# A change to a kernel

A Trainium2 kernel in raw Bass. Each change is traced through the code before it is run; then its result is given, and at the end why.

## The inputs

From the reference program:

~~~python
kernel_name = 'mk_sandwich_d1_jaxref_r8_e04fa8'
_drawn_inputs = setup_inputs
def setup_inputs(seed: int=0):
    np.random.seed(seed)
    _w = jnp.asarray
    def _L0_attn_setup():
        import jax, jax.numpy as jnp
        import numpy as np
        DIM = 256
        HIDDEN = 256
        HEADS = 4
        HD = HIDDEN // HEADS
        EPS = 1e-06
        BATCH = 4
        SEQ = 256
        key = jax.random.key(seed)
        k0, k1, k2, k3 = jax.random.split(key, 4)
        s = 0.02
        x = jax.random.normal(k0, (BATCH, SEQ, DIM), dtype=jnp.float32)
        W_in = jax.random.normal(k1, (HIDDEN, DIM), dtype=jnp.float32) * s
        W_gate = jax.random.normal(k2, (4 * HIDDEN, HIDDEN), dtype=jnp.float32) * s
        b_gate = jnp.zeros((4 * HIDDEN,), dtype=jnp.float32)
        rms_w = jnp.ones((HD,), dtype=jnp.float32)
        W_out = jax.random.normal(k3, (DIM, HIDDEN), dtype=jnp.float32) * s
        return {'x': x, 'W_in': W_in, 'W_gate': W_gate, 'b_gate': b_gate, 'rms_w': rms_w, 'W_out': W_out}
    _L0_attn_in = _L0_attn_setup()
    def _L0_ffn_setup():
        import jax, jax.numpy as jnp
        import numpy as np
        ALPHA = 1.702
        LIMIT = 7.0
        TOP_K = 4
        B, S, H = (1, 128, 256)
        E, D = (16, 256)
        key = jax.random.key(seed)
        ks = jax.random.split(key, 7)
        s = 0.02
        return {'hidden_states': jax.random.normal(ks[0], (B, S, H), dtype=jnp.float32), 'router_weight': jax.random.normal(ks[1], (E, H), dtype=jnp.float32) * s, 'router_bias': jax.random.normal(ks[2], (E,), dtype=jnp.float32) * s, 'gate_up_proj': jax.random.normal(ks[3], (E, H, 2 * D), dtype=jnp.float32) * s, 'gate_up_proj_bias': jax.random.normal(ks[4], (E, 2 * D), dtype=jnp.float32) * s, 'down_proj': jax.random.normal(ks[5], (E, D, H), dtype=jnp.float32) * s, 'down_proj_bias': jax.random.normal(ks[6], (E, H), dtype=jnp.float32) * s}
    _L0_ffn_in = _L0_ffn_setup()
    _d = {'L0_attn_x': _L0_attn_in['x'], 'L0_attn_W_in': _L0_attn_in['W_in'], 'L0_attn_W_gate': _L0_attn_in['W_gate'], 'L0_attn_b_gate': _L0_attn_in['b_gate'], 'L0_attn_rms_w': _L0_attn_in['rms_w'], 'L0_attn_W_out': _L0_attn_in['W_out'], 'L0_ffn_router_weight': _L0_ffn_in['router_weight'], 'L0_ffn_router_bias': _L0_ffn_in['router_bias'], 'L0_ffn_gate_up_proj': _L0_ffn_in['gate_up_proj'], 'L0_ffn_gate_up_proj_bias': _L0_ffn_in['gate_up_proj_bias'], 'L0_ffn_down_proj': _L0_ffn_in['down_proj'], 'L0_ffn_down_proj_bias': _L0_ffn_in['down_proj_bias']}
    _x0 = _d['L0_attn_x']
    _d['L0_attn_x'] = jax.random.normal(jax.random.fold_in(jax.random.key(seed), 1), (16, 256, 256), dtype=_x0.dtype)
    del _x0
    return _d
def setup_inputs(seed=0):
    import zlib
    import numpy as np
    out = dict(_drawn_inputs(seed))
    spreads = {'L0_attn_b_gate': (0.0, 0.1), 'L0_attn_rms_w': (1.0, 0.2)}
    factors = {}
    for name, (base, spread) in spreads.items():
        noise = np.random.default_rng([zlib.crc32(name.encode()), seed]).standard_normal(out[name].shape)
        drawn = base * np.exp(spread * noise) if base else spread * noise
        out[name] = jnp.asarray(drawn.astype(out[name].dtype))
    for name, factor in factors.items():
        out[name] = (out[name] * factor).astype(out[name].dtype)
    return out
~~~

## The kernel

This version passes the check below. Parts that the changes do not touch are left out, as marked.

~~~python
# ... lines 1 to 6 stand in the diff
TOKENS = BATCH * SEQ
HEADS, HD = 4, 64
PAIRS = 2
KT = DIM // P
BLK = 512
BT = BLK // P
NBLK = TOKENS // BLK
NTILE = TOKENS // P
GATES = 4 * DIM
CHUNKS = GATES // P
E, TOPK, FF = 16, 4, 256
ROW = DIM + 2 * E
REGION = TOKENS + P
# ... lines 20 to 30 stand in the diff
PART = 1024
PARTS_GU, PARTS_DN = E * KT * 2 * FF // PART, E * KT * DIM // PART
PARTS = PARTS_GU + PARTS_DN
LATE = 6
AHEAD = 3
EARLY_SPLIT = 8
X_BITS, A_BITS = 11, 9
PER_TURN = 96
C_IDENT, C_HALF, C_IOTA, C_BASE, C_DEST, C_SEL = 0, 128, 130, 146, 162, 178
# ... lines 40 to 47 stand in the diff
    c = np.zeros((P, C_LEN), np.float32)
    p = np.arange(P)
    c[:, C_IDENT:C_IDENT + P] = np.eye(P)
    c[:, C_HALF:C_HALF + 2] = (p[:, None] // HD) == np.arange(2)
    c[:, C_IOTA:C_IOTA + E] = np.arange(E)
    c[:, C_BASE:C_BASE + E] = np.arange(E) * REGION
    c[:, C_DEST:C_DEST + BT * TOPK] = (TOPK * (P * np.arange(BT)[None, :, None] + p[:, None, None])
                                       + np.arange(TOPK)).reshape(P, -1)
    for j in range(BT):
        for q in range(PAIRS):
            for half in range(2):
                lo = C_SEL + (j * PAIRS + q) * P + half * HD
# ... lines 60 to 67 stand in the diff
    for e in range(E):
        for part in range(3):
            b[32 * part + e, B_PICK + e * P:B_PICK + (e + 1) * P] = 1.0
    return c, b
class Link:
    def __init__(self, eng, sem):
        self.eng, self.sem, self.n, self.turn = eng, sem, 0, 0
    def __call__(self, ins, apart=False):
        ins.then_inc(self.sem, 1)
        self.n += 1
        self.eng.wait_ge(self.sem, self.n + self.turn)
        if apart:
            self.eng.nop(nofuse=True)
    def send(self, ins):
        ins.then_inc(self.sem, 1)
        self.n += 1
        return self.n + self.turn
    def wait(self, count):
        self.eng.wait_ge(self.sem, count)
    def start(self, i, per):
        self.turn, self.per, self.first = i * per, per, self.n
    def stop(self, turns):
        assert self.n - self.first == self.per, (self.n - self.first, self.per)
        self.n, self.turn = self.first + self.per * turns, 0
def build(nc, x, w_in, w_gate, b_gate, rms_w, w_out, w_router, b_router, w_gu, b_gu, w_dn, b_dn,
          cst, cstb, out):
    f32, bf16, f16 = mybir.dt.float32, mybir.dt.bfloat16, mybir.dt.float16
    i32, u32 = mybir.dt.int32, mybir.dt.uint32
# ... lines 96 to 98 left out
    ds = bass.ds
    ctx = ExitStack()
    with ctx:
        def sb(name, shape, dt=f32):
            return ctx.enter_context(nc.sbuf_tensor(name, shape, dt))
# ... lines 104 to 110 stand in the diff
        KB = sb("KB", [P, B_LEN], bf16)
        Wd = sb("Wd", [P, NTILE, E])
        bias_gu = sb("bias_gu", [P, 2 * FF], bf16)
        Bdn = sb("Bdn", [E, DIM])
        tab_row = sb("tab_row", [1, TILES], i32)
        tab_e = sb("tab_e", [1, TILES], i32)
        tab_pad = sb("tab_pad", [1, E], i32)
        small = sb("small", [P, 1024])
        arena = sb("arena", [P, 11552])
        PS = ctx.enter_context(nc.psum_tensor("PS", [P, 8, 512], f32))
        W16 = W[:, :].bitcast(f16)
        KBf = W[:, 0:B_LEN]
        ident = K[:, C_IDENT:C_IDENT + P]
        triB, oneB = KB[:, B_TRI:B_TRI + P], KB[:, B_ONE:B_ONE + P]
        at = [0]
        def cut(n, parts=P):
            lo = at[0]
            at[0] += n
            assert at[0] <= 11552
            return arena[0:parts, lo:lo + n]
        WcT = cut(KT * GATES).rearrange("p (k g) -> p k g", k=KT)
        WoT = cut(PAIRS * DIM).rearrange("p (k g) -> p k g", k=PAIRS)
        WrT = cut(KT * E).rearrange("p (k g) -> p k g", k=KT)
        xn = cut(BT * DIM).rearrange("p (j d) -> p j d", j=BT)
        xT = cut(KT * BLK).rearrange("p (k t) -> p k t", k=KT)
        stage = at[0]
        g_o = [cut(PAIRS * BLK).rearrange("p (k t) -> p k t", k=PAIRS) for _ in range(2)]
        cell = [cut(PAIRS * BLK).rearrange("p (k t) -> p k t", k=PAIRS) for _ in range(2)]
        WgT = arena[:, stage:stage + KT * GATES].rearrange("p (k g) -> p k g", k=KT)
        WiT = arena[:, stage + KT * GATES:stage + KT * GATES + KT * DIM].rearrange("p (k g) -> p k g", k=KT)
# ... lines 141 to 143 left out
        bias_src = arena[:, stage - KT * BLK - BT * DIM:stage - KT * BLK - BT * DIM + 2 * FF]
        spread = [arena[:, stage - KT * BLK - BT * DIM + 2 * FF + n * P:
                        stage - KT * BLK - BT * DIM + 2 * FF + (n + 1) * P] for n in range(2)]
        bias_rest = arena[:, stage + 2 * PART:stage + 3 * PART]
# ... lines 148 to 166 stand in the diff
        yz = [cut(BT * DIM).rearrange("p (j d) -> p j d", j=BT) for _ in range(2)]
        zin = [W[:, n * PART:(n + 1) * PART].rearrange("p (k d) -> p k d", k=TOPK) for n in range(ZIN)]
        zs = [W[:, n * PART:(n + 1) * PART].rearrange("p (u k d) -> p u k d", u=2, k=2)
              for n in range(ZIN, ZIN + ZIN // 2)]
        sat = [0]
        def tiny(n, dt=f32, parts=P):
            lo = sat[0]
            sat[0] += n
            assert sat[0] <= 1024
            v = small[0:parts, lo:lo + n]
            return v if dt == f32 else v.bitcast(dt)
        bG = tiny(CHUNKS)
        rmsw = tiny(1)
        bR = tiny(E)
        mv1 = tiny(NTILE * 2).rearrange("p (j s) -> p j s", s=2)
        r1 = tiny(NTILE)
        nv, na, nb_, ny = tiny(NTILE), tiny(NTILE), tiny(NTILE), tiny(NTILE)
        st2 = tiny(BT * 6).rearrange("p (j s) -> p j s", s=6)
        mv2 = tiny(BT * 2).rearrange("p (j s) -> p j s", s=2)
        mv3 = tiny(BT * 2).rearrange("p (j s) -> p j s", s=2)
        mr1 = tiny(NTILE)
        rs = tiny(BT + BT * HEADS)
        r2, mr2, mr3 = tiny(BT), tiny(BT), tiny(BT)
        rT = tiny(P, parts=BT * HEADS)
        top = tiny(BT * 8).rearrange("p (j s) -> p j s", s=8)
        topi = tiny(BT * 8, u32).rearrange("p (j s) -> p j s", s=8)
        logit = tiny(BT * E).rearrange("p (j s) -> p j s", s=E)
        topf = tiny(BT * TOPK).rearrange("p (j s) -> p j s", s=TOPK)
        wexp = tiny(BT * TOPK).rearrange("p (j s) -> p j s", s=TOPK)
        wsum = tiny(BT)
        dest = tiny(BT * TOPK).rearrange("p (j s) -> p j s", s=TOPK)
        slotf = tiny(BT * TOPK).rearrange("p (j s) -> p j s", s=TOPK)
        slot = [tiny(BT * TOPK, i32) for _ in range(2)]
        nt_col, dl_col, end_col = [tiny(1, parts=E) for _ in range(3)]
        cnt_i = tiny(1, i32, parts=E)
        ssq = tiny(PARTS)
# ... lines 203 to 209 stand in the diff
        chosen = sb("chosen", [P, BT, E], bf16)
        before = sb("before", [P, E], bf16)
        mstep = sb("mstep", [P, E])
        ended = xT[0:E, 0, 0:TILES]
        rowf = xT[0:1, 1, 0:TILES]
        s_const, s_w, s_moe, s_gate = sem("s_const"), sem("s_w"), sem("s_moe"), sem("s_gate")
        s_last = sem("s_last")
        s_late, squared, peak_ready, peak_mm = sem("s_late"), sem("squared"), sem("peak_ready"), sem("peak_mm")
        scale_ready, high_done, low_done = sem("scale_ready"), sem("high_done"), sem("low_done")
        s_x = [sem(f"s_x{b}") for b in range(2)]
        bias_zero, bias_in, bias_done = sem("bias_zero"), sem("bias_in"), sem("bias_done")
# ... lines 221 to 233 left out
        rows_sent = [sem(f"rows_sent{b}") for b in range(2)]
        rows_free = sem("rows_free")
        v_link = sem("v_link")
# ... lines 237 to 247 stand in the diff
        zz_ready, zz_free = sem("zz_ready"), sem("zz_free")
        sT_mm, sT_ready = sem("sT_mm"), sem("sT_ready")
        rz_ready, yz_ready, yo_ready = sem("rz_ready"), sem("yz_ready"), sem("yo_ready")
# ... lines 251 to 267 left out
        def experts(eng, first, n):
            _, values = nc.values_load_multi_w_load_instructions(
                tab_e[0:1, ds(first, n)], engines=[eng], min_val=0, max_val=E - 1,
                skip_runtime_bounds_check_because="the table holds counts, capped at the last expert")
            return values
        def tiles(step, name=None):
            known = []
            for j in range(TILES + 3):
                if name and j + 2 >= len(known) and len(known) < TILES:
                    known += experts(name, len(known), min(HELD, TILES - len(known)))
                if name:
                    step(j, known[j] if j < TILES else None, known[j - 3] if j >= 3 else None)
                else:
                    step(j)
        def source(c):
            return W[:, ds((c + AHEAD) * PART, PART)]
        def halves(c, down):
            both = W16[:, ds(c * (2 * PART), 2 * PART)].rearrange("p (e h x) -> p h e x", e=2 if down else 1, h=2)
# ... lines 286 to 289 left out
        def _(sp):
            sp.sem_inc(rows_free, 2)
            sp.sem_inc(low_done, AHEAD)
            sp.sem_inc(squared, 1)
            sp.sem_inc(zz_free, ZIN // 2)
            sp.sem_inc(y2_ready, 2)
            sp.sem_inc(yz_ready, 2)
            def load_x(b):
                sp.dma_start(X[:, BT * b:BT * (b + 1), :], x_v[:, BT * b:BT * (b + 1), :]).then_inc(s_x[b % 2], 16)
            sp.dma_start(WiT, w_in).then_inc(s_gate, 16)
            sp.dma_start(WgT, w_gate).then_inc(s_gate, 16)
            load_x(0)
            sp.dma_start(K[:, :], cst).then_inc(s_const, 16)
            load_x(1)
            sp.dma_start(KBf, cstb).then_inc(s_const, 16)
            sp.dma_start(WoT, w_out).then_inc(s_w, 16)
            sp.dma_start(WrT, w_router).then_inc(s_w, 16)
            sp.dma_start(bG, b_gate).then_inc(s_w, 16)
            sp.dma_start(rmsw, rms_w).then_inc(s_w, 16)
            sp.dma_start(bR, b_router).then_inc(s_w, 16)
            for b in range(2, NBLK):
                sp.wait_ge(s_x[b % 2], 16 * (b // 2))
                load_x(b)
            sp.dma_start(Bdn[:, :], b_dn).then_inc(s_moe, 16)
            sp.wait_ge(kb_ready, 1)
            def load_weights(lo, hi, done):
                w, first = (w_gu, 0) if lo < PARTS_GU else (w_dn, PARTS_GU)
                sp.dma_start(W[:, (lo + AHEAD) * PART:(hi + AHEAD) * PART],
                             w[:, (lo - first) * PART:(hi - first) * PART]).then_inc(done, 16)
            for c in range(0, PARTS - LATE, 2):
                load_weights(c, c + 2, s_moe)
            sp.wait_ge(bias_zero, 1)
            for part in range(3):
                sp.dma_start(bias_src[32 * part:32 * part + E, :], b_gu).then_inc(bias_in, 16)
            sp.wait_ge(y_mm, NBLK)
            for c in range(PARTS - LATE, PARTS - 2, 2):
                load_weights(c, c + 2, s_late)
            sp.wait_ge(log_mm, NBLK)
            load_weights(PARTS - 2, PARTS, s_last)
            sp.wait_ge(tab_ready, 1)
            pad = K[:, C_PAD:C_PAD + ROW]
            for e in range(E):
                first = sp.value_load(tab_pad[0:1, e:e + 1], min_val=e * REGION, max_val=e * REGION + TOKENS)
                sp.dma_start(routed[ds(first, P), :], pad).then_inc(pad_sent, 16)
            sp.dma_start(routed[PAD0:PAD0 + P, :], pad).then_inc(pad_sent, 16)
            sp.wait_ge(pad_sent, 16 * (E + 1))
            for b in range(2):
# ... lines 337 to 347 stand in the diff
            z_v = expert_out[0:ZROWS, :].rearrange("(n p k) d -> n p k d", p=P, k=TOPK)
            def load_z(n, u):
                sp.dma_start(zin[u], z_v[ds(n, 1), :, :, :].rearrange("n p k d -> (n p) k d")).then_inc(z_in[u], 16)
            for u in range(ZIN):
                load_z(u, u)
            with sp.Fori(1, NTILE // ZIN) as i:
                for u in range(ZIN):
                    sp.wait_ge(zs_ready, ZIN * i + (u + 1 - ZIN))
                    load_z(ZIN * i + u, u)
            sp.wait_ge(out_sent, 16 * NBLK)
        @block.tensor
        def _(pe):
            mm = nc.tensor.matmul
            pe.wait_ge(s_gate, 16 * 2)
            for n in range(2):
                for m in range(KT):
                    for k in range(KT):
                        last = mm(PS[:, 2 * n + m, :], WiT[:, k, m * P:(m + 1) * P],
                                  WgT[:, k, n * 512:(n + 1) * 512], start=(k == 0), stop=(k == KT - 1))
                    last.then_inc(wc_mm, 1)
            def transposes_x(t):
                pe.wait_ge(xn_ready, t + 1)
                for k in range(KT):
                    for j in range(BT):
                        last = nc.tensor.transpose(PS[:, k, j * P:(j + 1) * P], xn[:, j, k * P:(k + 1) * P], ident)
# ... lines 373 to 389 left out
            def rms_transpose(t):
                pe.wait_ge(rms_ready, t + 1)
                nc.tensor.transpose(PS[0:BT * HEADS, 6, P:2 * P], rs[:, BT:BT + BT * HEADS], ident).then_inc(rT_mm, 1)
# ... lines 393 to 435 left out
            def peaks(which):
                pe.wait_ge(peak_ready, which + 1)
                nc.tensor.transpose(PS[:, 2, which * P:(which + 1) * P], spread[which], ident).then_inc(peak_mm, 1)
# ... lines 439 to 462 left out
            pe.wait_ge(s_const, 32)
# ... lines 464 to 470 left out
            mm(PS[0:E, 1, 0:1], before[:, :], KB[:, B_ONE:B_ONE + 1], start=True, stop=True).then_inc(cnt_mm, 1)
            pe.wait_ge(nt_ready, 1)
            mm(PS[0:E, 2, 0:1], K[0:E, C_TRI16:C_TRI16 + E], nt_col, start=True, stop=True).then_inc(end_mm, 1)
            pe.wait_ge(cmp_ready, 1)
            mm(PS[0:1, 3, 0:TILES], K[0:E, C_TRI16 + E - 1:C_TRI16 + E], ended, start=True, stop=True)
            mm(PS[0:1, 4, 0:TILES], dl_col, ended, start=True, stop=True).then_inc(tab_mm, 1)
            pe.wait_ge(tab_ready, 1)
            peaks(1)
            pe.wait_ge(bias_done, 1)
            pe.wait_ge(low_done, PARTS + AHEAD)
            def tile_transposes(j):
                pe.wait_ge(xg_in[j % UN], 16 * (j // UN + 1))
# ... lines 483 to 486 left out
            def gate_up(j, e):
# ... lines 488 to 497 left out
                last.then_inc(gu_mm, 1)
            def act_transposes(j):
                pe.wait_ge(act_ready, j + 1)
# ... lines 501 to 504 left out
            def down(j, e):
                pe.wait_ge(y2_ready, j + 1)
# ... lines 507 to 510 left out
                for k in range(KT):
                    hi, lo = [w[:, h * PART // 2 + k * DIM:h * PART // 2 + (k + 1) * DIM] for h in range(2)]
                    mm(acc, ah[j % 2][:, k, :], hi, start=(k == 0), stop=False)
                    mm(acc, ah[j % 2][:, k, :], lo, start=False, stop=False)
                    last = mm(acc, al[j % 2][:, k, :], hi, start=False, stop=(k == KT - 1))
                last.then_inc(y2_mm, 1)
            def tile_step(j, new, old):
                if j == 0:
                    tile_transposes(0)
                if j + 1 < TILES:
                    tile_transposes(j + 1)
                if j >= 2 and j - 2 < TILES:
                    act_transposes(j - 2)
                if j >= 3:
                    down(j - 3, old)
                if j < TILES:
                    gate_up(j, new)
            tiles(tile_step, mybir.EngineType.PE)
            def transpose_weights(g, b):
                pe.wait_ge(ws_ready, g + 1)
                for u in range(BT):
                    last = nc.tensor.transpose(PS[0:E, b, u * P:(u + 1) * P], ws[b][:, u, :], ident)
                last.then_inc(sT_mm, 1)
            def combine(g, b, more=True):
                pe.wait_ge(sT_ready, g + 1)
                pe.wait_ge(yz_ready, g + 1)
                for h in range(2):
                    for u in range(2):
                        mm(PS[:, 2 + 2 * b + h, u * DIM:(u + 1) * DIM], sT[b][:, (2 * h + u) * P:(2 * h + u + 1) * P],
                           Bdn[:, :], start=(u == 0), stop=False)
                if more:
# ... lines 542 to 548 stand in the diff
                    combine(2 * i + b, b)
            combine(NBLK - 2, 0)
            combine(NBLK - 1, 1, False)
        @block.scalar
        def _(act):
# ... lines 554 to 563 left out
            def gate_chunk(t, c, s0):
                kind, q = c // 2, c % 2
# ... lines 566 to 572 left out
                nc.scalar.activation((g_c, g_i, g_f, g_o[s0 % 2])[kind][:, q, :], PS[:, 2 + c % 2, :],
                                     ACT.Exp if kind == 1 else ACT.Tanh, bias=bG[:, c:c + 1],
                                     scale=1.0 if kind < 2 else 0.5).then_inc(gate_act, 1)
                if c == 5:
                    act.wait_ge(gate_act, 8 * t + 6)
                    copy(g_f, g_f, bias=0.5, scale=0.5).then_inc(f_ready, 1)
# ... lines 579 to 592 left out
            def square(t, par, later):
# ... lines 594 to 596 left out
                nc.scalar.activation(csq, cell[par], ACT.Square).then_inc(csq_ready, 1)
# ... lines 598 to 600 left out
            def tanh_c(t):
                act.wait_ge(cn_ready, t + 1)
                nc.scalar.activation(cn, cn, ACT.Tanh, scale=rmsw).then_inc(tanh_ready, 1)
# ... lines 604 to 616 left out
            def squares(c):
                act.wait_ge(squared, c + 1)
                nc.scalar.activation(junk, source(c), ACT.Square, accum_out=ssq[:, ds(c, 1)]).then_inc(squared, 1)
            def high(c, down):
                act.wait_ge(low_done, c + 1)
                hi, lo = halves(c, down)
                nc.scalar.activation(hi, source(c).rearrange("p (e x) -> p e x", e=2 if down else 1), ACT.Copy,
                                     scale=w_scale[down]).then_inc(high_done, 1)
            def step(s, s0, i=None):
# ... lines 626 to 630 left out
                for c in range(CHUNKS):
# ... lines 632 to 637 left out
                    if c == CHUNKS - 1 and s0 == NBLK:
                        act.wait_ge(scale_ready, 1)
# ... lines 640 to 683 left out
            act.wait_ge(scale_ready, 2)
# ... lines 685 to 687 left out
            def evac_tile(j):
                act.wait_ge(tr_mm, j + 1)
                copy(xh[j % 2], PS[:, j % 2, 0:DIM].rearrange("p (k t) -> p k t", k=KT),
                     scale=float(2 ** X_BITS)).then_inc(xh_ready, 1)
            def tile_step(j):
                if j == 0:
                    evac_tile(0)
# ... lines 695 to 709 stand in the diff
                    copy(yb[u], PS[:, 6 + (j + 1) % 2, 0:DIM], scale=wgt[u]).then_inc(y2_ready, 1)
            tiles(tile_step)
            def store(g):
                act.wait_ge(yo_ready, g + 1)
                act.dma_start(out_v[:, ds(BT * g, BT), :], X[:, ds(BT * g, BT), :]).then_inc(out_sent, 16)
            def stage_weights(g, b):
                copy(ws[b], Wd[:, ds(BT * g, BT), :]).then_inc(ws_ready, 1)
# ... lines 717 to 721 left out
            for g in range(NBLK + 2):
# ... lines 723 to 727 left out
                if g >= 2:
                    act.wait_ge(rz_ready, g - 1)
                    for u in range(BT):
                        last = nc.scalar.activation(
                            yz[b][:, u, :], PS[:, 2 + 2 * b + u // 2, (u % 2) * DIM:(u % 2 + 1) * DIM],
                            ACT.Identity, bias=mr2[:, u:u + 1], scale=r2[:, u:u + 1])
# ... lines 734 to 738 left out
        def _(pool):
            def wait(s, n):
                pool.wait_ge(s, n)
                if not isinstance(n, int):
                    pool.nop(nofuse=True)
            def scatter(t):
# ... lines 745 to 747 left out
                for jk in range(BT * TOPK):
# ... lines 749 to 751 left out
                    idx = slot[b][:, jk:jk + 1].bitcast(u32)
                    pool.indirect_dma_start(routed, bass.IndirectOffsetOnAxis(ap=idx, axis=0),
                                            rows[b][:, jk // TOPK, :], None).then_inc(rows_sent[lane], 16)
                for lane in range(2):
                    pool.wait_ge(rows_sent[lane], 16 * per * (t + 1))
# ... lines 757 to 784 stand in the diff
                    wait(zz_free, (ZIN // 2) * i + (u // 2 + 1))
                pool.tensor_tensor(zs[u // 2][:, u % 2], zin[u][:, 0:2, :], zin[u][:, 2:4, :], ALU.add).then_inc(zs_ready, 1)
            with pool.Fori(0, NTILE // ZIN) as i:
# ... lines 788 to 790 left out
        def _(dve):
            v = nc.vector
            L = Link(dve, v_link)
            def newton(w, o, last=None):
                a, b, y, s = na[:, 0:w], nb_[:, 0:w], ny[:, 0:w], nv[:, 0:w]
                L(v.tensor_scalar(a.bitcast(i32), s.bitcast(i32), 1, None, ALU.logical_shift_right))
                L(v.tensor_scalar(y.bitcast(i32), a.bitcast(i32), -1.0, MAGIC, ALU.mult, ALU.add))
                for n in range(3):
                    L(v.tensor_tensor(a, y, y, ALU.mult))
                    L(v.scalar_tensor_tensor(b, a, -0.5, s, ALU.mult, ALU.mult))
                    (last if last and n == 2 else L)(
                        v.scalar_tensor_tensor(y if n < 2 else o, b, 1.5, y, ALU.add, ALU.mult))
            v.memset(before[:, :], 0.0).then_inc(before_ready, 1)
            def stats_x(place):
                for j in range(BT):
                    last = v.bn_stats(st2[:, j, :], X[:, ds(place + j, 1), :].rearrange("p n d -> p (n d)"))
# ... lines 807 to 810 left out
                L(v.tensor_copy(mv1[:, ds(place, BT), :], mv2))
            def norms_x(lo, hi):
                L(v.tensor_scalar(nv[:, 0:hi - lo], mv1[:, lo:hi, 1], LN_EPS, None, ALU.add))
                newton(hi - lo, r1[:, lo:hi])
                v.scalar_tensor_tensor(mr1[:, lo:hi], mv1[:, lo:hi, 0], -1.0, r1[:, lo:hi], ALU.mult,
                                       ALU.mult).then_inc(r1_ready, 1)
# ... lines 817 to 820 left out
            v.tensor_scalar(bG[:, 4:8], bG[:, 4:8], 0.5, None, ALU.mult).then_inc(half_b, 1)
            dve.wait_ge(s_const, 32)
# ... lines 823 to 859 left out
            def block_norms(t, mid, old):
# ... lines 861 to 872 left out
                if old:
                    v.scalar_tensor_tensor(mr3, mv3[:, :, 0], -1.0, rs[:, 0:BT], ALU.mult, ALU.mult).then_inc(r3_ready, 1)
# ... lines 875 to 877 left out
            def y_norm(done=r2_ready):
# ... lines 879 to 881 left out
                L.wait(n)
                n = L.send(v.tensor_scalar(y.bitcast(i32), a.bitcast(i32), -1.0, MAGIC, ALU.mult, ALU.add))
                for turn in range(3):
                    yield
                    L.wait(n)
                    n = L.send(v.tensor_tensor(a, y, y, ALU.mult))
                    yield
                    L.wait(n)
                    n = L.send(v.scalar_tensor_tensor(b, a, -0.5, x, ALU.mult, ALU.mult))
                    yield
                    L.wait(n)
                    n = L.send(v.scalar_tensor_tensor(r2 if turn == 2 else y, b, 1.5, y, ALU.add, ALU.mult))
                yield
                L.wait(n)
                v.scalar_tensor_tensor(mr2, mv2[:, :, 0], -1.0, r2, ALU.mult, ALU.mult).then_inc(done, 1)
            def scale_cell(t, par):
                dve.wait_ge(rb_mm, t + 1)
                v.tensor_tensor(cn, cell[par], PS[:, 4:6, :], ALU.mult).then_inc(cn_ready, 1)
            def hidden(t, par):
                dve.wait_ge(tanh_ready, t + 1)
                v.scalar_tensor_tensor(hT, g_o[par], 1.0, cn, ALU.add, ALU.mult).then_inc(h_ready, 1)
            JK = [P, BT, TOPK, E]
            def choose(t, par):
                dve.wait_ge(log_mm, t + 1)
                L(v.tensor_tensor(logit, PS[:, 7, 0:BT * E].rearrange("p (j e) -> p j e", e=E),
                                  bR.unsqueeze(1).to_broadcast([P, BT, E]), ALU.add), True)
# ... lines 908 to 913 left out
                v.tensor_tensor(wexp, top[:, :, 0:TOPK], top[:, :, 0:1].to_broadcast([P, BT, TOPK]),
                                ALU.subtract).then_inc(wdiff, 1)
                L(v.tensor_copy(topf, topi[:, :, 0:TOPK]))
                L(v.tensor_tensor(oh[:, :, :, :], K[:, C_IOTA:C_IOTA + E].unsqueeze(1).unsqueeze(1).to_broadcast(JK),
                                  topf.unsqueeze(3).to_broadcast(JK), ALU.is_equal))
                with nc.allow_low_precision("counts up to four are exact in bfloat16"):
                    v.tensor_reduce(chosen[:, :, :], oh[:, :, :, :].rearrange("p j k e -> p j e k"), AX,
                                    ALU.add).then_inc(chosen_ready, 1)
            def row_tails(t, par):
                def product(src):
                    return L.send(v.tensor_tensor(prod[:, :, :, :], oh[:, :, :, :], src.unsqueeze(3).to_broadcast(JK),
                                                  ALU.mult))
                def total(o):
                    return L.send(v.tensor_reduce(o, prod[:, :, :, :].rearrange("p j k e -> p j e k"), AX, ALU.add))
                Wb = Wd[:, ds(BT * t, BT), :]
                n = product(dest)
                dve.wait_ge(wexp_ready, t + 1)
# ... lines 931 to 937 stand in the diff
                L.send(v.tensor_scalar(dest, dest, float(TOPK * BLK), None, ALU.add))
                n = L.send(v.tensor_tensor(wexp, wexp, wsum.unsqueeze(2).to_broadcast([P, BT, TOPK]), ALU.mult))
                yield
                L.wait(n)
                n = product(wexp)
                yield
                L.wait(n)
# ... lines 945 to 951 stand in the diff
                dve.wait_ge(rank_mm, t + 1)
                L(v.tensor_tensor(slot_e[:, :, :], PS[:, 7, 256:256 + BT * E].rearrange("p (j e) -> p j e", e=E),
                                  K[:, C_BASE:C_BASE + E].unsqueeze(1).to_broadcast([P, BT, E]), ALU.add))
                L(v.tensor_tensor(prod[:, :, :, :], oh[:, :, :, :],
                                  slot_e[:, :, :].unsqueeze(2).to_broadcast(JK), ALU.mult))
                L(v.tensor_reduce(slotf, prod[:, :, :, :], AX, ALU.add))
                v.tensor_copy(slot[par].rearrange("p (j k) -> p j k", k=TOPK), slotf).then_inc(slot_ready, 1)
                L(v.tensor_reduce(mstep[:, :], chosen[:, :, :].rearrange("p j e -> p e j"), AX, ALU.add))
                v.tensor_tensor(before[:, :], before[:, :], mstep[:, :], ALU.add).then_inc(before_ready, 1)
            def alternate(one, other):
                chains = [one, other]
# ... lines 963 to 966 left out
            def scales(which):
# ... lines 968 to 970 left out
                v.tensor_copy(spread[which], peak.to_broadcast([P, P])).then_inc(peak_ready, 1)
                dve.wait_ge(peak_mm, which + 1)
                L(v.tensor_reduce(peak_all, PS[:, 2, which * P:(which + 1) * P], AX, ALU.max))
# ... lines 974 to 979 stand in the diff
                    power(w_scale[0], -1, 205)
# ... lines 981 to 991 stand in the diff
                dve.nop(nofuse=True)
                hi, lo = halves(c, down)
                v.scalar_tensor_tensor(lo, source(c).rearrange("p (e x) -> p e x", e=2 if down else 1), w_scale[down],
                                       hi, ALU.mult, ALU.subtract).then_inc(low_done, 1)
# ... lines 996 to 1002 stand in the diff
                yield L(v.tensor_copy(mid_part, rest))
                yield L(v.tensor_tensor(rest, rest, mid_part, ALU.subtract))
                yield v.tensor_copy(bias_gu[64:96, :], rest[64:96, :]).then_inc(bias_done, 1)
            def step(s, s0, i=None):
# ... lines 1007 to 1018 left out
                if s0 == NBLK:
                    dve.wait_ge(xT_mm, KT * NBLK)
                    v.memset(bias_src, 0.0).then_inc(bias_zero, 1)
# ... lines 1022 to 1047 left out
            L(v.tensor_tensor(tab_pad[:, :], PS[0:1, 0, 0:E], K[0:1, C_BASE:C_BASE + E], ALU.add))
            L(v.tensor_scalar(cnt_i, PS[0:E, 1, 0:1], float(P - 1), None, ALU.add))
            L(v.tensor_scalar(cnt_i, cnt_i, 7, None, ALU.logical_shift_right))
            L(v.tensor_copy(nt_col, cnt_i))
            v.tensor_scalar(dl_col, nt_col, -float(P), float(REGION), ALU.mult, ALU.add).then_inc(nt_ready, 1)
            low(EARLY_SPLIT - 2, 0)
            dve.wait_ge(end_mm, 1)
            L(v.tensor_copy(end_col, PS[0:E, 2, 0:1]))
            v.tensor_scalar(ended, K[0:E, C_TILE:C_TILE + TILES], end_col, None, ALU.is_ge).then_inc(cmp_ready, 1)
            low(EARLY_SPLIT - 1, 0)
            dve.wait_ge(tab_mm, 1)
            L(v.scalar_tensor_tensor(rowf, K[0:1, C_TILE:C_TILE + TILES], float(P), PS[0:1, 4, 0:TILES],
                                     ALU.mult, ALU.add))
            L(v.tensor_scalar(tab_row[:, :], rowf, float(PAD0), None, ALU.min))
            v.tensor_scalar(tab_e[:, :], PS[0:1, 3, 0:TILES], float(E - 1), None, ALU.min).then_inc(tab_ready, 1)
            scales(1)
            parts = bias_parts()
            for c in range(EARLY_SPLIT, PARTS_GU):
                low(c, 0)
                next(parts, None)
            with dve.Fori(0, PARTS_DN // 4) as i:
                for n in range(PARTS_GU, PARTS_GU + 4):
                    low(4 * i + n, 1)
            def x_low(j):
                dve.wait_ge(xh_ready, j + 1)
                v.scalar_tensor_tensor(xl[j % 2], PS[:, j % 2, 0:DIM].rearrange("p (k t) -> p k t", k=KT),
                                       float(2 ** X_BITS), xh[j % 2], ALU.mult, ALU.subtract).then_inc(xl_ready, 1)
            def a_low(j):
                dve.wait_ge(ah_ready, j + 1)
                v.scalar_tensor_tensor(al[j % 2], PS[:, 4 + j % 2, 0:FF].rearrange("p (k t) -> p k t", k=KT),
                                       act_scale, ah[j % 2], ALU.mult, ALU.subtract).then_inc(al_ready, 1)
            def tile_step(j):
                b = j % 2
# ... lines 1081 to 1096 stand in the diff
            def sum_pairs(g, b, h):
                dve.wait_ge(zs_ready, BT * g + (2 * h + 2))
                dve.nop(nofuse=True)
                dve.wait_ge(zz_free, 2 * g + (h + 3))
                v.tensor_tensor(zz[h], zs[2 * b + h][:, :, 0, :], zs[2 * b + h][:, :, 1, :],
                                ALU.add).then_inc(zz_ready, 1)
            def add_z(g, b):
                dve.wait_ge(yz_ready, g + 3)
                for u in range(BT):
                    Xu = X[:, ds(BT * g + u, 1), :]
                    last = v.tensor_tensor(Xu, Xu, yz[b][:, u:u + 1, :], ALU.add)
                    if u < BT - 1:
                        yield
                last.then_inc(yo_ready, 1)
            def group(g, b, first=False, last=False):
                def rest():
                    if not last:
                        for h in range(2):
                            sum_pairs(g + 1, 1 - b, h)
                            yield
                    if not first:
                        yield from add_z(g - 1, 1 - b)
                dve.wait_ge(zz_free, 2 * g + 6)
                stats(lambda j: PS[:, 2 + 2 * b + j // 2, (j % 2) * DIM:(j % 2 + 1) * DIM], mv2, LN_EPS)
# ... lines 1121 to 1131 left out
def kernel(**inputs):
# ... lines 1133 to 1137 left out
    order = (3, 0, 1, 2)
# ... lines 1139 to 1143 left out
    arrays = {
# ... lines 1145 to 1148 left out
        "rms_w": np.ascontiguousarray(np.tile(a["L0_attn_rms_w"], 2).reshape(P, 1)),
# ... lines 1150 to 1166 left out
~~~

## The check

Each version is built for the chip and then run in the instruction-level simulator with its race detector on. The run must end, and the outputs must be finite and agree with the reference within bounds. A version can fail by a data race, a semaphore race, a deadlock, NaN or inf, wrong values, a read of memory that it has not written, or a refusal by the build. The simulator fills memory that was never written with NaN and refuses most reads of bytes that still belong to an earlier tile.

## Change 1, to the kernel above

~~~diff
--- before.py
+++ after.py
@@ -1,6 +1,7 @@
 import concourse.bass as bass
 from concourse import mybir
 from contextlib import ExitStack
+import math
 import numpy as np
 P = 128
 BATCH, SEQ, DIM = 16, 256, 256
@@ -20,11 +21,13 @@
 PAD0 = E * REGION
 ZROWS = TOKENS * TOPK
 TILES = -(-(ZROWS + E * (P - 1)) // P)
-UN = 6
+UN = 8
 TURNS = -(-TILES // UN)
 TILES = TURNS * UN
 HELD = 16
 LIMIT, ALPHA = 7.0, 1.702
+GLU_TOP = LIMIT * (1.0 + math.tanh(LIMIT * ALPHA / 2))
+EXP_LOW = 40
 LN_EPS, RMS_EPS = 1e-5, 1e-6
 MAGIC = float(0x5F3759DF)
 ZIN = 8
@@ -40,8 +43,7 @@
 C_TILE = C_SEL + 8 * P
 C_TRI16 = C_TILE + TILES
 C_PAD = C_TRI16 + E
-C_DUMP = C_PAD + ROW
-C_LEN = C_DUMP + UN
+C_LEN = C_PAD + ROW
 B_TRI, B_ONE, B_PICK = 0, 128, 256
 B_LEN = B_PICK + E * P
 def constants():
@@ -60,8 +62,7 @@
                 c[j * HEADS + 2 * q + half, lo:lo + HD] = 1.0
     c[:, C_TILE:C_TILE + TILES] = np.arange(TILES)
     c[:E, C_TRI16:C_TRI16 + E] = np.arange(E)[:, None] <= np.arange(E)
-    c[:, C_PAD + DIM:C_PAD + DIM + E] = 2 * ZROWS
-    c[:, C_DUMP:C_DUMP + UN] = ZROWS + P * np.arange(UN) + p[:, None]
+    c.view(np.int32)[:, C_PAD + DIM:C_PAD + ROW:2] = ZROWS + P * np.arange(E) + p[:, None]
     b = np.zeros((P, B_LEN), np.float32)
     b[:, B_TRI:B_TRI + P] = p[:, None] < p
     b[:, B_ONE:B_ONE + P] = 1.0
@@ -104,7 +105,7 @@
         def sem(name):
             return ctx.enter_context(nc.semaphore(name))
         routed = nc.dram_tensor("routed", [PAD0 + P, ROW], f32, kind="Internal").ap()
-        expert_out = nc.dram_tensor("expert_out", [ZROWS + UN * P, DIM], f32, kind="Internal").ap()
+        expert_out = nc.dram_tensor("expert_out", [ZROWS + E * P, DIM], f32, kind="Internal").ap()
         X = sb("X", [P, NTILE, DIM])
         W = sb("W", [P, (PARTS + AHEAD) * PART])
         K = sb("K", [P, C_LEN])
@@ -148,19 +149,18 @@
         junk = cut(PART // 2).bitcast(bf16)
         rows = [cut(BT * ROW).rearrange("p (j d) -> p j d", j=BT) for _ in range(2)]
         at[0] = 0
-        xg = [cut(ROW) for _ in range(UN)]
+        xg = [cut(DIM) for _ in range(UN)]
+        meta = [cut(2) for _ in range(UN)]
+        identY = cut(P)
         xh, xl, ah, al = [[cut(DIM // 2).bitcast(f16).rearrange("p (k t) -> p k t", k=KT) for _ in range(2)]
                           for _ in range(4)]
-        gate = [cut(FF) for _ in range(2)]
         up = [cut(FF) for _ in range(2)]
         sg = [cut(FF) for _ in range(2)]
         glu = [cut(FF) for _ in range(2)]
         act_ = [cut(FF) for _ in range(2)]
         yb = [cut(DIM) for _ in range(UN)]
-        dst = [cut(1).bitcast(u32) for _ in range(UN)]
-        dstf = [cut(1) for _ in range(UN)]
-        wgt = [cut(1) for _ in range(UN)]
-        wraw = [cut(1) for _ in range(UN)]
+        dst = [m[:, 0:1].bitcast(u32) for m in meta]
+        wgt = [m[:, 1:2] for m in meta]
         zz = [cut(2 * DIM).rearrange("p (u d) -> p u d", u=2) for _ in range(2)]
         sT = [cut(BT * P, E) for _ in range(2)]
         ws = [cut(BT * E).rearrange("p (j e) -> p j e", j=BT) for _ in range(2)]
@@ -203,7 +203,7 @@
         peak, peak_all, expo = tiny(1), tiny(1), tiny(1, i32)
         w_scale = [tiny(1), tiny(1)]
         gu_one, gu_inv, act_scale, y_inv = tiny(1), tiny(1), tiny(1), tiny(1)
-        gu_hi, gu_lo = tiny(1), tiny(1)
+        gu_hi, gu_lo, glu_hi, tanh_scale = tiny(1), tiny(1), tiny(1), tiny(1)
         oh = sb("oh", [P, BT, TOPK, E])
         prod = sb("prod", [P, BT, TOPK, E])
         slot_e = sb("slot_e", [P, BT, E])
@@ -237,11 +237,12 @@
         cnt_mm, nt_ready, end_mm, cmp_ready = sem("cnt_mm"), sem("nt_ready"), sem("end_mm"), sem("cmp_ready")
         tab_mm, tab_ready, pad_sent = sem("tab_mm"), sem("tab_ready"), sem("pad_sent")
         xg_in = [sem(f"xg_in{u}") for u in range(UN)]
+        meta_in = [sem(f"meta_in{u}") for u in range(UN)]
+        identY_ready = sem("identY_ready")
         tr_mm, xh_ready, xl_ready, gu_mm = sem("tr_mm"), sem("xh_ready"), sem("xl_ready"), sem("gu_mm")
-        gate_ready, sg_ready, act_ready = sem("gate_ready"), sem("sg_ready"), sem("act_ready")
+        sg_ready, act_ready = sem("sg_ready"), sem("act_ready")
         aT_mm, ah_ready, al_ready, y2_mm = sem("aT_mm"), sem("ah_ready"), sem("al_ready"), sem("y2_mm")
         y2_ready = sem("y2_ready")
-        dst_copied, dst_ready = sem("dst_copied"), sem("dst_ready")
         y_sent = [sem(f"y_sent{u}") for u in range(UN)]
         z_in = [sem(f"z_in{u}") for u in range(ZIN)]
         zs_ready = sem("zs_ready")
@@ -337,11 +338,14 @@
                 sp.wait_ge(rows_sent[b], 16 * BT * TOPK * NBLK // 2)
             def load_tile(j, u):
                 r = sp.value_load(tab_row[0:1, j:j + 1], min_val=0, max_val=PAD0)
-                sp.dma_start(xg[u], routed[ds(r, P), :]).then_inc(xg_in[u], 16)
-            for j in range(TILES):
+                e = sp.value_load(tab_e[0:1, j:j + 1], min_val=0, max_val=E - 1)
                 if j >= UN:
                     sp.wait_ge(tr_mm, j + 1 - UN)
-                    sp.wait_ge(dst_ready, j + 1 - UN)
+                sp.dma_start(xg[u], routed[ds(r, P), 0:DIM]).then_inc(xg_in[u], 16)
+                if j >= UN:
+                    sp.wait_ge(y_sent[u], 16 * (j // UN))
+                sp.dma_start(meta[u], routed[ds(r, P), ds(e * 2 + DIM, 2)]).then_inc(meta_in[u], 16)
+            for j in range(TILES):
                 load_tile(j, j % UN)
             for u in range(UN):
                 sp.wait_ge(y_sent[u], 16 * TURNS)
@@ -542,7 +546,8 @@
                     transpose_weights(g + 1, 1 - b)
                 for h in range(2):
                     pe.wait_ge(zz_ready, 2 * g + (h + 1))
-                    mm(PS[:, 2 + 2 * b + h, :], ident, zz[h], start=False, stop=True).then_inc(zz_free, 1)
+                    mm(PS[:, 2 + 2 * b + h, :], identY, zz[h], start=False, stop=True).then_inc(zz_free, 1)
+            pe.wait_ge(identY_ready, 1)
             transpose_weights(0, 0)
             with pe.Fori(0, NBLK // 2 - 1) as i:
                 for b in range(2):
@@ -695,15 +700,16 @@
                 if j + 1 < TILES:
                     evac_tile(j + 1)
                 if 0 <= j - 1 < TILES:
-                    act.wait_ge(gate_ready, j)
-                    nc.scalar.activation(sg[(j + 1) % 2], gate[(j + 1) % 2], ACT.Tanh, scale=ALPHA / 2).then_inc(sg_ready, 1)
+                    act.wait_ge(gu_mm, j)
+                    nc.scalar.activation(sg[(j + 1) % 2], PS[:, 2 + (j + 1) % 2, 0:FF], ACT.Tanh,
+                                         scale=tanh_scale).then_inc(sg_ready, 1)
                 if 0 <= j - 2 < TILES:
                     act.wait_ge(aT_mm, j - 1)
                     copy(ah[j % 2], PS[:, 4 + j % 2, 0:FF].rearrange("p (k t) -> p k t", k=KT),
                          scale=act_scale).then_inc(ah_ready, 1)
                 if j >= 3:
                     u = (j - 3) % UN
-                    act.wait_ge(dst_ready, j - 2)
+                    act.wait_ge(meta_in[u], 16 * ((j - 3) // UN + 1))
                     if j - 3 >= UN:
                         act.wait_ge(y_sent[u], 16 * ((j - 3) // UN))
                     act.wait_ge(y2_mm, j - 2)
@@ -757,28 +763,12 @@
                 pool.sem_inc(rows_free, 1)
             for t in range(NBLK):
                 scatter(t)
-            pool.wait_ge(tab_ready, 1)
-            def tile_step(j, e, _):
-                if j >= 2 and j - 2 < TILES:
-                    u = (j - 2) % UN
-                    wait(y2_ready, j + 1)
-                    pool.indirect_dma_start(expert_out, bass.IndirectOffsetOnAxis(ap=dst[u], axis=0),
-                                            yb[u], None).then_inc(y_sent[u], 16)
-                if j < TILES:
-                    u = j % UN
-                    turn = j // UN
-                    if turn:
-                        wait(y_sent[u], 16 * turn)
-                    wait(xg_in[u], 16 + 16 * turn)
-                    pool.tensor_copy(wraw[u], xg[u][:, ds(e + (DIM + E), 1)])
-                    pool.tensor_copy(dstf[u], xg[u][:, ds(e + DIM, 1)]).then_inc(dst_copied, 1)
-                    wait(dst_copied, j + 1)
-                    pool.tensor_scalar(wgt[u], wraw[u], y_inv, None, ALU.mult)
-                    pool.tensor_scalar(dst[u], dstf[u], K[:, C_DUMP + u:C_DUMP + u + 1], None,
-                                       ALU.min).then_inc(dst_ready, 1)
-            pool.wait_ge(scale_ready, 2)
-            pool.wait_ge(bias_done, 1)
-            tiles(tile_step, mybir.EngineType.Pool)
+            for j in range(TILES):
+                u = j % UN
+                pool.wait_ge(meta_in[u], 16 * (j // UN + 1))
+                pool.wait_ge(y2_ready, j + 3)
+                pool.indirect_dma_start(expert_out, bass.IndirectOffsetOnAxis(ap=dst[u], axis=0),
+                                        yb[u], None).then_inc(y_sent[u], 16)
             def pair_sums(n, u, i):
                 wait(z_in[u], 16 * i + 16)
                 if u % 2 == 0:
@@ -931,7 +921,9 @@
                 m = L.send(v.tensor_reduce(wsum, wexp, AX, ALU.add))
                 yield
                 L.wait(m)
-                total(rows[par][:, :, DIM:DIM + E])
+                tails = rows[par][:, :, DIM:ROW].rearrange("p j (e two) -> p j e two", two=2)
+                with nc.allow_low_precision("one row number below 2^24 is the only term"):
+                    total(tails[:, :, :, 0].bitcast(i32))
                 m = L.send(v.reciprocal(wsum, wsum))
                 yield
                 L.wait(m)
@@ -945,7 +937,7 @@
                 n = total(Wb)
                 yield
                 L.wait(n)
-                n = L.send(v.tensor_scalar(rows[par][:, :, DIM + E:ROW], Wb, 0.5, None, ALU.mult))
+                n = L.send(v.tensor_scalar(tails[:, :, :, 1], Wb, 0.5, None, ALU.mult))
                 yield
                 L.wait(n)
             def slots(t, par):
@@ -974,6 +966,7 @@
                 L(v.tensor_scalar(expo, peak_all.bitcast(i32), 23, None, ALU.logical_shift_right))
                 L(v.tensor_scalar(expo, expo, 1, None, ALU.add))
                 L(v.tensor_scalar(expo, expo, 1, None, ALU.logical_shift_right))
+                L(v.tensor_scalar(expo, expo, EXP_LOW, None, ALU.max))
                 def power(o, sign, exponent):
                     return v.tensor_scalar(o.bitcast(i32), expo, sign * 2.0 ** 23, exponent * 2.0 ** 23, ALU.mult, ALU.add)
                 if which == 0:
@@ -981,11 +974,15 @@
                     power(gu_inv, 1, 49 - X_BITS)
                     power(act_scale, 1, 49 - X_BITS + A_BITS)
                     L(power(gu_one, -1, 205 + X_BITS))
-                    v.tensor_scalar(gu_lo, gu_one, -LIMIT, None, ALU.mult)
-                    L(v.tensor_scalar(gu_hi, gu_one, LIMIT, None, ALU.mult))
+                    v.tensor_scalar(gu_lo, gu_one, 1.0 - LIMIT, None, ALU.mult)
+                    v.tensor_scalar(glu_hi, gu_one, GLU_TOP, None, ALU.mult)
+                    v.tensor_scalar(tanh_scale, gu_inv, ALPHA / 2, None, ALU.mult)
+                    v.tensor_tensor(act_scale, act_scale, gu_inv, ALU.mult)
+                    L(v.tensor_scalar(gu_hi, gu_one, 1.0 + LIMIT, None, ALU.mult))
                 else:
                     power(w_scale[1], -1, 205)
                     L(power(y_inv, 1, 49 - A_BITS))
+                    v.tensor_scalar(identY, ident, y_inv, None, ALU.mult).then_inc(identY_ready, 1)
                 dve.sem_inc(scale_ready, 1)
             def low(c, down):
                 dve.wait_ge(high_done, c + 1)
@@ -996,7 +993,8 @@
             def bias_parts():
                 rest, mid_part = bias_rest[:, 0:2 * FF], bias_rest[:, 2 * FF:3 * FF].bitcast(bf16)
                 dve.wait_ge(bias_in, 48)
-                yield L(v.tensor_scalar(bias_src[:, :], bias_src[:, :], gu_one, None, ALU.mult))
+                yield L(v.tensor_scalar(bias_src[:, 0:FF], bias_src[:, 0:FF], gu_one, None, ALU.mult))
+                yield L(v.tensor_scalar(bias_src[:, FF:2 * FF], bias_src[:, FF:2 * FF], 1.0, gu_one, ALU.add, ALU.mult))
                 yield L(v.tensor_copy(bias_gu[:, :], bias_src[:, :]))
                 yield L(v.tensor_tensor(rest, bias_src[:, :], bias_gu[:, :], ALU.subtract))
                 v.tensor_copy(bias_gu[32:64, :], rest[32:64, :])
@@ -1081,16 +1079,13 @@
                 if j == 0:
                     x_low(0)
                     x_low(1)
-                if j < TILES:
-                    dve.wait_ge(gu_mm, j + 1)
-                    v.tensor_scalar(gate[b], PS[:, 2 + b, 0:FF], gu_inv, LIMIT, ALU.mult, ALU.min).then_inc(gate_ready, 1)
-                    L.send(v.tensor_scalar(up[b], PS[:, 2 + b, FF:2 * FF], gu_hi, gu_lo, ALU.min, ALU.max))
                 if j + 2 < TILES:
                     x_low(j + 2)
                 if j < TILES:
                     dve.wait_ge(sg_ready, j + 1)
-                    L(v.scalar_tensor_tensor(glu[b], sg[b], 1.0, gate[b], ALU.add, ALU.mult))
-                    v.scalar_tensor_tensor(act_[b], up[b], gu_one, glu[b], ALU.add, ALU.mult).then_inc(act_ready, 1)
+                    L.send(v.tensor_scalar(up[b], PS[:, 2 + b, FF:2 * FF], gu_hi, gu_lo, ALU.min, ALU.max))
+                    L(v.scalar_tensor_tensor(glu[b], sg[b], 1.0, PS[:, 2 + b, 0:FF], ALU.add, ALU.mult))
+                    v.scalar_tensor_tensor(act_[b], glu[b], glu_hi, up[b], ALU.min, ALU.mult).then_inc(act_ready, 1)
                 if 0 <= j - 1 < TILES:
                     a_low(j - 1)
             tiles(tile_step)
~~~

### Trace

1. Hunks in order.
- `import math`; `UN` 6→8; new `GLU_TOP`, `EXP_LOW`.
- `C_DUMP` removed; pad tails become int32 row numbers at even columns.
- `expert_out` grows to `ZROWS + E * P` rows.
- Arena: `xg` shrinks to `DIM`; `meta`, `identY` new; `gate`, `dstf`, `wraw` gone; `dst`, `wgt` are views of `meta`.
- `glu_hi`, `tanh_scale` new in `small`.
- Semaphores: `meta_in` ×8, `identY_ready` added; `gate_ready`, `dst_copied`, `dst_ready` removed.
- SP `load_tile`: second `value_load`, two DMAs, wait on `y_sent`.
- PE `combine` uses `identY`.
- ACT tanh reads PSUM bank 2/3; waits `gu_mm`, `meta_in`.
- Pool tile loop reduced to the scatter.
- DVE: interleaved `tails`, `expo` floor, new scales, `identY` write, `bias_parts` split, `tile_step` reordered.

2. Sizes. (16384 + 16·127)/128 rounds up to 144; 144 = 18·8 = 24·6, so `TILES` stays 144 and `TURNS` = 18. Arena second phase, in words: `xg` 2048, `meta` 16, `identY` 128, `xh..al` 1024, `up..act_` 2048, `yb` 2048, `zz` 1024, `sT` 1024, `ws` 128, `yz` 2048, sum 11536 ≤ 11552. `K` shrinks by 6 columns. `small` gains two words and the semaphores a net 10 (8 + 1 − 3, plus 2 each for `xg_in`, `y_sent`); the semaphore total depends on lines left out.

3. `identY` placement. It lies at `arena[:, 2064:2192]`. The first phase has `WcT` at 0..2048 and `WoT = cut(PAIRS * DIM)` at 2048..2560. So `identY` overwrites `WoT`. Is the last PE read of `WoT` ordered before the write? The write is in `scales(1)`, after `dve.wait_ge(peak_mm, 2)`, which `peaks(1)` raises. `peaks(1)` follows the block loop in PE program order, and the Trainium skill, "TensorE: Matmul & The Clock Gate", states that matmuls complete in program order. Closed. PE reads it after `pe.wait_ge(identY_ready, 1)`; `y_inv` is written under `L(power(y_inv, ...))`. `meta` at 2048..2064 is loaded after `tab_ready`, later than all `WoT` use.

4. New scales, `which == 0`. `L(power(gu_one, ...))` waits for its own increment. `tanh_scale` reads `gu_inv` and `act_scale` is read and rewritten; both were written before that linked instruction, in the same arrangement that covered `act_scale` for its readers. That precedent is not enough alone: the `L` wait on a later DVE instruction is the only cover, and the closing `L(... gu_hi ...)` plus `dve.sem_inc(scale_ready, 1)` publishes them. With `which == 1`, `sem_inc(scale_ready)` follows an unlinked `identY` write, but `identY` has its own semaphore.

5. Banks 2/3, readers. ACT at step j reads `PS[:, 2 + (j+1)%2, 0:FF]`, tile j−1, after `gu_mm ≥ j`. DVE for tile j reads both halves after `sg_ready ≥ j + 1`, so ACT and DVE never share the bank at once. Is DVE's read ordered after the matmul? Through ACT: `gu_mm`, then `sg_ready`. PE rewrites the bank in `gate_up(j+2)`, issued after `act_transposes(j)` with `pe.wait_ge(act_ready, j + 1)`. `act_ready` comes from the last DVE instruction, after both bank reads. Tile 0: `gate_up(2)` waits `act_ready ≥ 1`. Tile 143: no rewrite until `combine`, after `act_transposes(143)`. The waits inside `gate_up` are left out.

6. DVE `tile_step`. `L.send(up)`, `L(glu)` waits for both counts, then `act_` reads `glu`, `up`: covered. Rewrite of `up[b]`, `glu[b]` at tile j+2: the `act_` read of tile j raised `act_ready`, PE waited, `gu_mm`, `sg_ready` chain back. `sg[b]` rewrite by ACT at tile j+2 waits `gu_mm ≥ j+3`, behind `act_ready ≥ j+1`. One PSUM input per instruction. Deadlock? DVE step j does `x_low(j+2)`, needing ACT `evac_tile(j+2)` at ACT step j+1, which precedes tanh(j) there; this order is unchanged. `x_low(j+2)` overwrites `xl[j%2]`, read by `gate_up(j)`, and the removed `dve.wait_ge(gu_mm, j + 1)` used to cover it. What covers it now? `xh_ready ≥ j+3` comes from `evac_tile(j+2)`, after `tr_mm ≥ j+3`. On PE, `tile_transposes(j+2)` is issued in step j+1, after `gate_up(j)` in step j, so its completion implies `gate_up(j)` is done. Closed by `act.wait_ge(tr_mm, j + 1)`.

7. `meta[u]`. Written by SP DMA; read by ACT (`scale=wgt[u]`) and the Pool scatter (`dst[u]`), each after `meta_in[u] ≥ 16·(turn+1)`. Reload for j = 8 waits `y_sent[0] ≥ 16`, the scatter of tile 0, which waited `y2_ready ≥ 3` (2 preset plus ACT's copy of tile 0). Both readers are done. j = 143: u = 7, `y_sent[7] ≥ 272`; final wait 288 = 16·18. Cycle? SP stalls at meta(j) until tile j−8 is scattered; that needs PE step j−5, which needs `xg` up to j−4, already issued. No cycle. `xg[u]` now has PE as sole reader, covered by `tr_mm`.

8. Tail values. Token rows hold `dest` as int32 at column 2e, 0.5·weight at 2e+1. `ds(e*2 + DIM, 2)` picks the pair for `tab_e[j]`. Rows in expert e's region all chose e. Pad rows give `ZROWS + P·e + p` < 18432, in range, weight 0. Written through `c.view(np.int32)`, moved only by DMA. The reduce writes int32 under `allow_low_precision`; VectorE converts, values below 2^24 are exact.

9. Dump rows of `expert_out`. Formerly the dump block was per slot u, ordered by `y_sent[u]`. Now it is per expert. How many tiles lie beyond the last expert? Counts average 1024; Σ ceil(count/128) is about 128 + 8 = 136, so about 8 tiles remain. For these `tab_row` is capped at `PAD0` and `tab_e` at 15. Each loads the pad block and scatters all 128 rows to `ZROWS + 1920 + p`. Take j = 142 (u = 6) and j = 143 (u = 7): Pool waits `meta_in[7]` and `y2_ready ≥ 146`, neither involving `y_sent[6]`. The only `y_sent` waits are for tile j−8. The Trainium skill, "DMA: Bandwidth & Descriptors", states that DMAs on one queue are not ordered and only the completion semaphore orders them. Two writes to the same DRAM rows are therefore unordered. Reaching 144 real tiles needs nearly every count to be 1 above a multiple of 128, so at least two spare tiles are near certain. Expert 15's last partial tile collides with them too. How finely the detector follows indirect destinations, the Trainium skill does not say.

10. Arithmetic. `glu = (tanh+1)·gate·gu_one`, capped by `GLU_TOP·gu_one`; monotone above zero, so equal to clamping the gate. `up` carries +1 through the bias, bounds shifted by 1. `act_` has `gu_one²`; `act_scale` gains a second `gu_inv`, total 2^9. `y_inv` moves from `wgt` to `identY`, a power of two. Values agree.

11. Weighing. Space, banks, counts and values close. The write-after-write on the dump rows in step 9 has no ordering line on any schedule, though outputs never read those rows. A register or build refusal from the added `value_load` is possible but unshown. The expected first failure is the data race in `expert_out`.

Verdict before the run: it fails with a data race (chance of passing: 36 in 100).

### Result

The version failed with a data race.

~~~text
RaceCondition: Single-core race (core 0)
WRITE(expert_out) without proper synchronization with prior op WRITE(expert_out) that updates y_sent0 to 288, but this WRITE only waited on y_sent0 >= 272. Both are SDMA packets (numbered per (queue, engine) ring, over the whole run, in the order their producers registered them): prior is packet #264 on SWDGE queue 0 (qPoolDynamic) engine 1; current is packet #265 on SWDGE queue 0 (qPoolDynamic) engine 0: different SDMA engines of one queue, and nothing but a waited semaphore orders packets across engines. Remedy: wait the earlier DMA's semaphore before issuing the later one, or keep every pac [cut]
Prior Instruction I-21859 :  PL DMACopy out=[dt.float32@expert_out_set:[[256, 18432], [1, 256]]] in=[dt.float32@arena_set+5264:[[11552, 128], [1, 256]], dt.uint32@arena_set+2048:[[11552, 128], [1, 1]], R[Pool_last_index_21857]] queue=qPoolDynamic mode=Copy oob_is_err=True cce_op=AluOpType.bypass single_packet=False ant_dge_precooked=False  update:S[y_sent0]+=16
Current Instruction I-21864 :  PL DMACopy out=[dt.float32@expert_out_set:[[256, 18432], [1, 256]]] in=[dt.float32@arena_set+5520:[[11552, 128], [1, 256]], dt.uint32@arena_set+2050:[[11552, 128], [1, 1]], R[Pool_last_index_21862]] queue=qPoolDynamic mode=Copy oob_is_err=True cce_op=AluOpType.bypass single_packet=False ant_dge_precooked=False  update:S[y_sent1]+=16
~~~

## Trying a fix

Step 9 found it. `y_sent0` to 288 is the prior scatter, tile 136; the current one, on `y_sent1` from `arena_set+2050`, is tile 137 and knows only 272. From tile 128 on, each scatter must wait for its predecessor's full count, keeping the per-expert dump rows.

~~~diff
--- before.py
+++ after.py
@@ -768,4 +768,6 @@
                 pool.wait_ge(meta_in[u], 16 * (j // UN + 1))
                 pool.wait_ge(y2_ready, j + 3)
+                if j >= ZROWS // P:
+                    pool.wait_ge(y_sent[(j - 1) % UN], 16 * ((j - 1) // UN + 1))
                 pool.indirect_dma_start(expert_out, bass.IndirectOffsetOnAxis(ap=dst[u], axis=0),
                                         yb[u], None).then_inc(y_sent[u], 16)
~~~

At least `ZROWS // P` = 128 tiles are real, so every spare tile has j >= 128. Waiting on scatter j - 1 before scatter j orders all earlier scatters too, including expert 15's partial tile. The count is exact, and the next increment of that semaphore is issued after the wait. No scatter depends on a later one, so no cycle arises. The risk is a fault hidden in the combine phase. Chance of passing: 86 in 100.

The patched version passed the check.

The run confirms that waiting on the preceding scatter ends the race, and no second fault showed; the patched version was not run on a chip. It cures the fault but over-orders: real tiles from 128 on also wait, though only the spare tiles and expert 15's partial tile share rows. So "must wait" is too strong for them, and disjoint dump rows would need no such wait. The added wait of tile 128 is for tile 127. Expert 15's partial tile is 127 or later, so it is covered.

## Why change 1 failed

Only a waited completion semaphore orders one of these scatters' writes after another's, by the message and the Trainium skill, "DMA: Bandwidth & Descriptors". Before the change, each slot had its own `C_DUMP` block, and `wait(y_sent[u], 16 * turn)` ordered its reuse. The change gave blocks to experts, so spare tiles in different slots share one. `z_v` reads only `expert_out[0:ZROWS, :]`, so by the code only the checker objects (chip not run).

The trace in hindsight. Step 9 decided it with the real cause; the reported pair is tiles 136 and 137, its example 142 and 143. Step 9 is false in "Reaching 144 real tiles needs nearly every count to be 1 above a multiple": padding is at most 2032 rows, so 143 is the maximum and one spare tile always exists. "The only `y_sent` waits are for tile j−8" omits the final `16 * TURNS` wait. "Neither involving `y_sent[6]`" is too strong: a wait of 272 on `y_sent[6]` is inherited through SP and ACT, but it covers tile 134 and not tile 142. The failing run settles that the detector follows indirect destinations and that the build accepted the second `value_load`. Steps 2, 3, 5, 6 and 7 rested partly on left-out lines, and the patched version's pass showed no fault there. The count of about 8 spare tiles was an estimate.

To carry over. When a change rekeys the dump rows of an indirect scatter, for example from slot to expert, list which tiles share a destination, including the spare tiles that a capped table maps to one entry. Give each such pair disjoint rows or a wait, direct or inherited through other engines, on the earlier DMA's full completion count.
